# A change to a kernel

A Trainium2 kernel in raw Bass. Each change is traced through the code before it is run; then its result is given, and at the end why.

## The inputs

From the reference program:

~~~python
kernel_name = 'mk_macaron_d2_jaxref_r8_a4b6ee'
~~~

The reference program's inputs, by name, type and shape:

~~~text
L0_attn_x: float32 [8, 512, 128]
L0_attn_ema_out: float32 [128]
L0_attn_logit_decay: float32 []
L0_attn_log_tau: float32 []
L0_attn_log_blend: float32 []
L0_attn_logit_blend_seq: float32 []
L0_ffn_gate_w: float32 [128, 8]
L0_ffn_gate_b: float32 [8]
L0_ffn_w1: float32 [8, 128, 512]
L0_ffn_b1: float32 [8, 512]
L0_ffn_w2: float32 [8, 512, 128]
L0_ffn_b2: float32 [8, 128]
L1_attn_u: float32 [128]
L1_attn_W: float32 [384, 128]
L1_attn_b: float32 [384]
L1_attn_gamma: float32 [128]
L1_attn_beta: float32 [128]
L1_ffn_router_w: float32 [128, 8]
L1_ffn_w0_kernel: float32 [8, 128, 688]
L1_ffn_w1_kernel: float32 [8, 128, 688]
L1_ffn_wo_kernel: float32 [8, 688, 128]
~~~

## The kernel

This version passes the check below. Parts that the changes do not touch are left out, as marked.

~~~python
from contextlib import ExitStack
import concourse.bass as bass
from concourse import mybir
F32 = mybir.dt.float32
F16 = mybir.dt.float16
F32R = mybir.dt.float32r
BF16 = mybir.dt.bfloat16
I32 = mybir.dt.int32
U32 = mybir.dt.uint32
ALU = mybir.AluOpType
ACT = mybir.ActivationFunctionType
AX = mybir.AxisListType.X
P = 128
D = 128
B, T = 8, 512
NT = B * T // P
TPB = T // P
E = 8
LN_EPS = 1e-5
# ... lines 20 to 29 left out
CH = 128
NCH = T // CH
def flat(ap):
    return ap.rearrange("p a b -> p (a b)")
def after(eng, sem, value):
    if not (isinstance(value, int) and value <= 0):
        eng.wait_ge(sem, value)
def twice_each(eng, n, body):
    for u in range(2):
        body(0, u)
    with eng.Fori(1, n) as i:
        for u in range(2):
            body(i, u)
class Chain:
    def __init__(self, eng, sem):
        self.eng, self.sem, self.n = eng, sem, 0
    def __call__(self, instruction):
        self.n += 1
        instruction.then_inc(self.sem, 1)
        self.eng.wait_ge(self.sem, self.n)
class Stage:
    used = []
    def __init__(self, nc, ctx, name):
        self.nc, self.ctx, self.name = nc, ctx, name
    def sb(self, name, shape, dt=F32):
        return self.ctx.enter_context(self.nc.sbuf_tensor(f"{self.name}_{name}", shape, dt))
    def ps(self, name, shape, dt=F32):
        return self.ctx.enter_context(self.nc.psum_tensor(f"{self.name}_{name}", shape, dt))
    def sem(self, name):
        handle = self.nc.alloc_semaphore(f"{self.name}_{name}")
        Stage.used.append(handle)
        return handle
    def block(self):
        return self.ctx.enter_context(self.nc.Block())
def recycle(nc):
    nc.clear_and_free_semaphores(list(Stage.used))
    Stage.used.clear()
    nc.all_engine_barrier()
# ... lines 68 to 74 stand in the diff
        wrows = st.sb("wrows", [P, 3, D])
        scal = st.sb("scal", [P, 8])
        nscal = st.sb("nscal", [P, 8])
        ema = st.sb("ema", [P, 4])
        pt = st.ps("pt", [P, 512])
# ... lines 80 to 86 stand in the diff
        s_sum = st.sem("sum")
        s_act = st.sem("act")
        s_vec = st.sem("vec")
        block = st.block()
        LOADS = 16 * 12
        @block.sync
        def _(sp):
            sp.dma_start(k.X[:, :, :], dram.x.rearrange("b (j p) d -> p (b j) d", p=P)).then_inc(s_load, 16)
            sp.dma_start(k.GW0[:, :], dram.gate_w).then_inc(s_load, 16)
            sp.dma_start(k.RW1[:, :], dram.router_w).then_inc(s_load, 16)
# ... lines 97 to 99 left out
            sp.dma_start(wrows[:, :, :], dram.W.rearrange("(c p) d -> p c d", p=P)).then_inc(s_load, 16)
            with nc.allow_non_contiguous_dma("a few columns of one word"):
                sp.dma_start(ema[:, 0:1], dram.ema.rearrange("(p a) -> p a", a=1)).then_inc(s_load, 16)
                cols = k.COLS[:, :]
                sp.dma_start(cols[:, 0:1], dram.u.rearrange("(p a) -> p a", a=1)).then_inc(s_load, 16)
                sp.dma_start(cols[:, 1:2], dram.gamma.rearrange("(p a) -> p a", a=1)).then_inc(s_load, 16)
                sp.dma_start(cols[:, 2:3], dram.beta.rearrange("(p a) -> p a", a=1)).then_inc(s_load, 16)
                sp.dma_start(cols[:, 3:6], dram.b.rearrange("(c p) -> p c", p=P)).then_inc(s_load, 16)
            sp.wait_ge(s_zero, 1)
            rows = 16 * P
# ... lines 110 to 117 stand in the diff
                act.dma_start(scal[:, n:n + 1], name.rearrange("(a e) -> a e", a=1).to_broadcast([P, 1]))\
                   .then_inc(s_act, 16)
            act.wait_ge(s_act, 48)
            nc.scalar.activation(nscal[:, 0:1], scal[:, 0:1], ACT.Exp).then_inc(s_act, 1)
            nc.scalar.activation(nscal[:, 1:3], scal[:, 1:3], ACT.Exp, scale=-1.0).then_inc(s_act, 1)
            act.wait_ge(s_tr, 1)
            nc.scalar.copy(k.B1T[:, :], pt[:, 0:E * FC0]).then_inc(s_act, 1)
            nc.scalar.copy(k.WT[:, :], pt[:, P:P + 3 * P]).then_inc(s_act, 1)
            act.wait_ge(s_sum, 1)
            nc.scalar.activation(ema[:, 2:3], pe_[:, 0:1], ACT.Sqrt).then_inc(s_act, 1)
        @block.gpsimd
        def _(pool):
            nc.gpsimd.memset(k.IDENT[:, :], 1.0).then_inc(s_iota, 1)
            nc.gpsimd.memset(k.TRIU[:, :], 1.0).then_inc(s_iota, 1)
            nc.gpsimd.memset(k.ONESB[:, :], 1.0).then_inc(s_iota, 1)
# ... lines 133 to 138 stand in the diff
            nc.gpsimd.iota(ids[:, 1, :], pattern=[[0, NT]], base=0, channel_multiplier=1).then_inc(s_iota, 1)
# ... lines 140 to 146 stand in the diff
                                    base=0, pattern=[[1, P]], channel_multiplier=-1).then_inc(s_pool, 1)
            nc.gpsimd.affine_select(out=k.PAST[:, :], in_=k.PAST[:, :], compare_op=ALU.is_gt,
                                    fill=-4.0, base=0, pattern=[[-1, P]], channel_multiplier=1).then_inc(s_pool, 1)
            nc.gpsimd.memset(k.FIRST[0:1, 0:NT:TPB], 0.0).then_inc(s_pool, 1)
            nc.gpsimd.memset(k.RESET[:, 0:E * NT:NT], 0.0).then_inc(s_pool, 1)
        @block.vector
        def _(dve):
            link = Chain(dve, s_vec)
            nc.vector.memset(zeros[:, :], 0.0).then_inc(s_zero, 1)
# ... lines 156 to 173 left out
        def _(pe):
            pe.wait_ge(s_load, LOADS)
            pe.wait_ge(s_pool, 5)
            nc.tensor.transpose(pt[:, 0:E * FC0], bcol[:, :], k.IDENT[0:E * FC0, 0:E * FC0])
            for c in range(3):
                last = nc.tensor.transpose(pt[:, P + c * P:P + (c + 1) * P], wrows[:, c, :], k.IDENT[:, :])
# ... lines 180 to 295 stand in the diff
    link(nc.vector.tensor_reduce(w.m[:, :], L, AX, ALU.max))
    link(nc.vector.tensor_tensor(w.p[:, :, :], L, over(w.m[:, :]), ALU.subtract))
    dve.wait_ge(s_exp, 1)
    link(nc.vector.tensor_reduce(w.m[:, :], w.q[:, :, :], AX, ALU.add))
    link(nc.vector.reciprocal(w.r[:, :], w.m[:, :]))
# ... lines 301 to 309 left out
class Work:
    def __init__(self, st):
        self.p, self.q, self.s = (st.sb(n, [P, NT, E]) for n in "pqs")
        self.m, self.r, self.a, self.b, self.c, self.g = (st.sb("v" + n, [P, NT]) for n in "mrabcg")
def route0(nc, name, k):
    with ExitStack() as ctx:
        st = Stage(nc, ctx, name)
# ... lines 317 to 320 left out
        NB = 4
# ... lines 322 to 326 left out
        s_vec = st.sem("vec")
# ... lines 328 to 330 left out
        s_use = st.sem("use")
        block = st.block()
        @block.scalar
        def _(act):
            act.wait_ge(s_vec, 2)
            nc.scalar.activation(w.q[:, :, :], w.p[:, :, :], ACT.Exp).then_inc(s_exp, 1)
# ... lines 337 to 383 left out
def experts0(nc, name, k, dram, delta):
    with ExitStack() as ctx:
        st = Stage(nc, ctx, name)
# ... lines 387 to 397 left out
        s_tr = st.sem("tr")
        s_xt = st.sem("xt")
# ... lines 400 to 404 left out
        block = st.block()
        @block.sync
        def _(sp):
            def load(i, u):
                e = 2 * i + u
                after(sp, s_dn, e - 1)
                sp.dma_start(w1[u][:, :], dram.w1[bass.ds(e, 1), :, :].rearrange("a d f -> (a d) f"))\
                  .then_inc(s_w[u], 16)
                sp.dma_start(w2[u][:, :, :], dram.w2[bass.ds(e, 1), :, :].rearrange("a (c p) d -> p (a c) d", p=P))\
                  .then_inc(s_w[u], 16)
            twice_each(sp, E // 2, load)
# ... lines 416 to 425 stand in the diff
                                             out_offset=bass.IndirectOffsetOnAxis(ap=k.SLOT_ROW[0:CAP0, 1, e:e + 1],
                                                                                  axis=0),
                                             in_=eo[0:CAP0, e, :], in_offset=None, bounds_check=NT * P - 1,
                                             oob_is_err=False).then_inc(s_sca, 16)
        @block.tensor
        def _(pe):
            pe.wait_ge(s_gat, 16 * E)
            for e in range(E):
                last = nc.tensor.transpose(psX[:, e // 4, (e % 4) * CAP0:(e % 4 + 1) * CAP0], xe[0:CAP0, e, :],
# ... lines 435 to 437 left out
            def expert(i, u):
                e = 2 * i + u
                pe.wait_ge(s_w[u], 32 * (i + 1))
                for c in range(FC0):
                    last = nc.tensor.matmul(psA[u][:, c * CAP0:(c + 1) * CAP0], w1[u][:, c * P:(c + 1) * P],
# ... lines 443 to 448 left out
                for c in range(FC0):
                    last = nc.tensor.matmul(psB[u][0:CAP0, 0:D], hid[u][:, c, :], w2[u][:, c, :],
# ... lines 451 to 454 left out
        def _(act):
            def gelu(i, u):
                e = 2 * i + u
                after(act, s_dn, e - 1)
                act.wait_ge(s_up, e + 1)
                for c in range(FC0):
                    nc.scalar.activation(hid[u][:, c, :], psA[u][:, c * CAP0:(c + 1) * CAP0], ACT.Gelu_apprx_tanh,
                                         bias=k.B1T[:, bass.ds(e * FC0 + c, 1)]).then_inc(s_hid, 1)
            twice_each(act, E // 2, gelu)
        @block.vector
        def _(dve):
            dve.wait_ge(s_tr, 1)
            for h in range(2):
                nc.vector.tensor_copy(xet[:, h * 4 * CAP0:(h + 1) * 4 * CAP0], psX[:, h, 0:4 * CAP0]).then_inc(s_xt, 1)
            def evacuate(i, u):
                e = 2 * i + u
                dve.wait_ge(s_dn, e + 1)
                nc.vector.tensor_copy(eo[0:CAP0, bass.ds(e, 1), :].rearrange("p a d -> p (a d)"),
                                      psB[u][0:CAP0, 0:D]).then_inc(s_eo, 1)
            twice_each(dve, E // 2, evacuate)
# ... lines 475 to 485 stand in the diff
        seq = st.sb("seq", [P, NT])
        fam = st.sb("fam", [P, NT])
        em = st.sb("em", [P, NT])
# ... lines 489 to 612 stand in the diff
        w = Work(st)
# ... lines 614 to 623 left out
        NB = 4
# ... lines 625 to 627 left out
        psM = st.ps("psM", [P, 512])
        s_hot = st.sem("hot")
        s_use = st.sem("use")
        psC = st.ps("psC", [P, 2, NT * E])
        psN = st.ps("psN", [P, 512])
        s_vec = st.sem("vec")
        s_exp = st.sem("exp")
# ... lines 635 to 640 stand in the diff
            nc.scalar.activation(w.q[:, :, :], w.p[:, :, :], ACT.Exp).then_inc(s_exp, 1)
        @block.vector
        def _(dve):
            link = Chain(dve, s_vec)
# ... lines 645 to 718 left out
def experts1(nc, name, k, dram, delta):
    with ExitStack() as ctx:
        st = Stage(nc, ctx, name)
# ... lines 722 to 744 left out
        s_tr = st.sem("tr")
# ... lines 746 to 757 left out
        block = st.block()
# ... lines 759 to 787 left out
        def _(pool):
            def gather(n):
                e, h = n // 2, n % 2
                if n >= 2:
                    pool.wait_ge(s_tr, n - 1)
                for g in range(HALF):
                    col = (h * HALF + g) * E + e
                    nc.gpsimd.indirect_dma_start(
                        out=xe[h][:, g, :], out_offset=None, in_=dram.normed[:, :],
                        in_offset=bass.IndirectOffsetOnAxis(ap=k.SRC_ROW[:, col:col + 1], axis=0))\
                      .then_inc(s_xe[h], 16)
            def scatter(n):
# ... lines 800 to 802 left out
                for g in range(HALF):
                    col = (h * HALF + g) * E + e
                    pool.wait_ge(s_eo, HALF * n + g + 1)
                    nc.gpsimd.indirect_dma_start(
# ... lines 807 to 817 stand in the diff
        @block.tensor
        def _(pe):
            def turn(n, e, h):
                pe.wait_ge(s_xe[h], 16 * HALF * (e + 1))
                after(pe, s_xl, n)
                for g in range(HALF):
                    last = nc.tensor.transpose(psX[:, g * CAP1:(g + 1) * CAP1], xe[h][:, g, :], k.IDENT[:, :])
                last.then_inc(s_tr, 1)
# ... lines 826 to 836 left out
            def turn_back(n):
                pe.wait_ge(s_et, n + 1)
                after(pe, s_eo, HALF * n)
                for g in range(HALF):
                    last = nc.tensor.transpose(psO[:, g * P:(g + 1) * P], eot[:, g * CAP1:(g + 1) * CAP1],
                                               k.IDENT[:, :])
                last.then_inc(s_op, 1)
            def unit(n, e, u, h, last):
# ... lines 845 to 958 left out
def attention1(nc, name, k):
    with ExitStack() as ctx:
        st = Stage(nc, ctx, name)
# ... lines 962 to 965 left out
        S = [st.sb(f"S{u}", [P, CH + 1, B, 3]) for u in range(2)]
        HB = B // 2
# ... lines 968 to 975 left out
        s_tr = st.sem("tr")
        s_x = st.sem("x")
        block = st.block()
        XT = k.XT[:, :].rearrange("p (b t) -> p b t", b=B)
        STEPS = CH + 1
# ... lines 981 to 1048 left out
        def _(dve):
# ... lines 1050 to 1076 left out
            dve.wait_ge(s_tr, NCH)
            for b in range(B):
                add_piece(NCH - 1, b)
def store(nc, k, out, left):
    with ExitStack() as ctx:
        st = Stage(nc, ctx, "store")
        s_out = st.sem("out")
        fold = Fold(nc, st, k, *left) if left is not None else None
        block = st.block()
# ... lines 1086 to 1104 stand in the diff
            u, W, b, gamma, beta, router_w, w0k, w1k, wok, out):
    dram = Names()
    dram.x, dram.ema, dram.log_tau, dram.log_blend, dram.logit_blend_seq = x, ema, log_tau, log_blend, logit_blend_seq
    dram.gate_w, dram.gate_b, dram.w1, dram.b1, dram.w2, dram.b2 = gate_w, gate_b, w1, b1, w2, b2
    dram.u, dram.W, dram.b, dram.gamma, dram.beta = u, W, b, gamma, beta
    dram.router_w, dram.w0k, dram.w1k, dram.wok = router_w, w0k, w1k, wok
    dram.normed = nc.dram_tensor("normed", (B * T, D), F32).ap()
    dram.delta0 = [nc.dram_tensor(f"delta{n}", (B * T, D), F32).ap() for n in range(2)]
    dram.delta1 = [nc.dram_tensor(f"delta_b{n}", (B * T, D), F32).ap() for n in range(2)]
    with ExitStack() as ctx:
# ... lines 1115 to 1125 stand in the diff
        k.ONES = st.sb("ONES", [P, P])
        k.IDENTB = st.sb("IDENTB", [P, P], BF16)
        k.PAST = st.sb("PAST", [P, P], BF16)
        k.FIRST = st.sb("FIRST", [P, NT])
# ... lines 1130 to 1133 left out
        k.GW0 = st.sb("GW0", [P, E])
        k.RW1 = st.sb("RW1", [P, E])
        k.GB0 = st.sb("GB0", [1, NT, E])
# ... lines 1137 to 1139 left out
        k.COLS = st.sb("COLS", [P, 8])
        k.SCAL = st.sb("SCAL", [P, 8])
        k.EMA = st.sb("EMA", [P, 2])
        k.GATE0 = st.sb("GATE0", [P, NT])
        k.SLOT_ROW = st.sb("SLOT_ROW", [P, 2, E], U32)
        k.SRC_ROW = st.sb("SRC_ROW", [P, B * E], U32)
        k.DST_ROW = st.sb("DST_ROW", [P, B * E], U32)
# ... lines 1147 to 1180 stand in the diff
        'L1_attn_u', 'L1_attn_W', 'L1_attn_b', 'L1_attn_gamma', 'L1_attn_beta',
        'L1_ffn_router_w', 'L1_ffn_w0_kernel', 'L1_ffn_w1_kernel', 'L1_ffn_wo_kernel']
_OUT = (B, T, D)
# ... lines 1184 to 1198 left out
~~~

## The check

Each version is built for the chip and then run in the instruction-level simulator with its race detector on. The run must end, and the outputs must be finite and agree with the reference within bounds. A version can fail by a data race, a semaphore race, a deadlock, NaN or inf, wrong values, a read of memory that it has not written, or a refusal by the build. The simulator fills memory that was never written with NaN and refuses most reads of bytes that still belong to an earlier tile.

## Change 1, to the kernel above

~~~diff
--- before.py
+++ after.py
@@ -68,7 +68,7 @@
 def setup(nc, k, dram):
     with ExitStack() as ctx:
         st = Stage(nc, ctx, "set")
-        zeros = st.sb("zeros", [P, 16 * D])
+        zeros = k.ZEROS
         iota = st.sb("iota", [P, E * CAP1], I32)
         ids = st.sb("ids", [P, 3, NT], I32)
         bcol = st.sb("bcol", [E * FC0, P])
@@ -80,7 +80,7 @@
         pe_ = st.ps("pe", [P, 512])
         s_load = st.sem("load")
         s_zero = st.sem("zero")
-        s_zdma = st.sem("zdma")
+        k.s_zeroed = st.sem("zeroed")
         s_pool = st.sem("pool")
         s_iota = st.sem("iota")
         s_tr = st.sem("tr")
@@ -110,8 +110,7 @@
             for y in dram.delta0 + dram.delta1:
                 for n in range(NT // 16):
                     sp.dma_start(y[n * rows:(n + 1) * rows, :].rearrange("(p a) d -> p (a d)", p=P),
-                                 zeros[:, :]).then_inc(s_zdma, 16)
-            sp.wait_ge(s_zdma, 16 * 4 * (NT // 16))
+                                 zeros[:, :]).then_inc(k.s_zeroed, 16)
         @block.scalar
         def _(act):
             for n, name in enumerate((dram.log_tau, dram.log_blend, dram.logit_blend_seq)):
@@ -133,6 +132,7 @@
             nc.gpsimd.memset(k.ONES[:, :], 1.0).then_inc(s_iota, 1)
             nc.gpsimd.memset(k.PAST[:, :], 0.0).then_inc(s_iota, 1)
             nc.gpsimd.memset(k.FIRST[:, :], -4.0).then_inc(s_iota, 1)
+            nc.gpsimd.memset(k.COLS[:, 6:7], LN_EPS).then_inc(s_iota, 1)
             nc.gpsimd.memset(k.RESET[:, :], 1.0).then_inc(s_iota, 1)
             nc.gpsimd.iota(iota[:, :], pattern=[[1, E * CAP1]], base=0, channel_multiplier=0).then_inc(s_iota, 1)
             nc.gpsimd.iota(ids[:, 0, :], pattern=[[1, NT]], base=0, channel_multiplier=0).then_inc(s_iota, 1)
@@ -140,7 +140,7 @@
             nc.gpsimd.iota(ids[:, 2, :], pattern=[[0, NT]], base=1, channel_multiplier=0).then_inc(s_iota, 1)
             for e in range(E):
                 nc.gpsimd.memset(k.RANK[:, e:e + 1], float(E - e)).then_inc(s_iota, 1)
-            pool.wait_ge(s_iota, 11 + E)
+            pool.wait_ge(s_iota, 12 + E)
             nc.gpsimd.affine_select(out=k.IDENT[:, :], in_=k.IDENT[:, :], compare_op=ALU.is_equal, fill=0.0,
                                     base=0, pattern=[[-1, P]], channel_multiplier=1).then_inc(s_pool, 1)
             nc.gpsimd.affine_select(out=k.TRIU[:, :], in_=k.TRIU[:, :], compare_op=ALU.is_ge, fill=0.0,
@@ -180,116 +180,169 @@
             last.then_inc(s_tr, 1)
             pe.wait_ge(s_vec, 3)
             nc.tensor.matmul(pe_[:, 0:1], k.ONES[:, :], ema[:, 1:2], start=True, stop=True).then_inc(s_sum, 1)
-def statistics(nc, dve, link, k, s_bn, fold=None):
-    for t in range(NT):
-        if fold is not None:
-            fold(t)
-        nc.vector.bn_stats(k.BN[:, t, :], k.X[:, t, :]).then_inc(s_bn, 1)
-    dve.wait_ge(s_bn, NT)
-    link(nc.vector.tensor_tensor(k.ST[:, 0, :], k.BN[:, :, 1], k.BN[:, :, 4], ALU.add))
-    link(nc.vector.tensor_tensor(k.ST[:, 1, :], k.BN[:, :, 1], k.BN[:, :, 4], ALU.subtract))
-    link(nc.vector.tensor_tensor(k.ST[:, 2, :], k.BN[:, :, 2], k.BN[:, :, 5], ALU.add))
-    link(nc.vector.tensor_scalar(k.MEAN[:, :], k.ST[:, 0, :], 0.5, None, ALU.mult))
-    link(nc.vector.tensor_tensor(k.ST[:, 0, :], k.ST[:, 1, :], k.ST[:, 1, :], ALU.mult))
-    link(nc.vector.tensor_scalar(k.ST[:, 2, :], k.ST[:, 2, :], 1.0 / D, LN_EPS, ALU.mult, ALU.add))
-    link(nc.vector.scalar_tensor_tensor(out=k.VARE[:, :], in0=k.ST[:, 0, :], scalar=0.25, in1=k.ST[:, 2, :],
-                                        op0=ALU.mult, op1=ALU.add))
+GROUPS = [slice(g * 8, (g + 1) * 8) for g in range(NT // 8)]
+QUADS = 2
+def tiles_of(group):
+    return list(range(NT))[group]
 class Fold:
-    def __init__(self, nc, st, k, delta, gate):
-        self.nc, self.k, self.delta, self.gate = nc, k, delta, gate
+    def __init__(self, nc, st, k, delta, gate, groups=GROUPS):
+        self.nc, self.k, self.delta, self.gate, self.groups = nc, k, delta, gate, groups
         self.y = st.sb("y", [P, NT, D])
-        self.s_y = [st.sem(f"y{q}") for q in range(4)]
+        self.s_y = [st.sem(f"y{g}") for g in range(len(groups))]
         self.s_f = st.sem("f")
     def load(self, sp):
-        n = NT // 4
-        for q in range(4):
-            sp.dma_start(self.y[:, q * n:(q + 1) * n, :],
-                         self.delta[q * n * P:(q + 1) * n * P, :].rearrange("(t p) d -> p t d", p=P))\
-              .then_inc(self.s_y[q], 16)
-    def add(self, dve, t, wait):
+        for g, group in enumerate(self.groups):
+            sp.dma_start(self.y[:, group, :], self.delta.rearrange("(t p) d -> p t d", p=P)[:, group, :])\
+              .then_inc(self.s_y[g], 16)
+    def add(self, dve, g):
+        nc, k, group = self.nc, self.k, self.groups[g]
+        dve.wait_ge(self.s_y[g], 16)
+        if self.gate is None:
+            for q in range(QUADS):
+                quad = slice(group.start + 4 * q * (group.step or 1), group.start + (4 * q + 3) * (group.step or 1) + 1,
+                             group.step)
+                nc.vector.tensor_tensor(k.X[:, quad, :], k.X[:, quad, :], self.y[:, quad, :], ALU.add)\
+                  .then_inc(self.s_f, 4)
+        else:
+            for t in tiles_of(group):
+                nc.vector.scalar_tensor_tensor(out=k.X[:, t, :], in0=self.y[:, t, :], scalar=self.gate[:, t:t + 1],
+                                               in1=k.X[:, t, :], op0=ALU.mult, op1=ALU.add).then_inc(self.s_f, 1)
+class Norm:
+    def __init__(self, nc, st, k, xn, groups=GROUPS, fold=None):
+        self.nc, self.k, self.xn, self.groups, self.fold = nc, k, xn, groups, fold
+        self.s_bn = st.sem("bn")
+        self.s_mv = st.sem("mv")
+        self.s_std = st.sem("std")
+        self.s_rs = st.sem("rs")
+        self.s_nb = st.sem("nb")
+        self.s_xv = st.sem("xv")
+        self.s_xa = st.sem("xa")
+    MV = 7
+    def vector(self, dve):
         nc, k = self.nc, self.k
-        if t % (NT // 4) == 0:
-            dve.wait_ge(self.s_y[t // (NT // 4)], 16)
-        if self.gate is not None:
-            nc.vector.scalar_tensor_tensor(out=k.X[:, t, :], in0=self.y[:, t, :], scalar=self.gate[:, t:t + 1],
-                                           in1=k.X[:, t, :], op0=ALU.mult, op1=ALU.add).then_inc(self.s_f, 1)
-        elif t % TPB == 0:
-            nc.vector.tensor_tensor(k.X[:, t:t + TPB, :], k.X[:, t:t + TPB, :], self.y[:, t:t + TPB, :], ALU.add)\
-              .then_inc(self.s_f, TPB)
-        if wait:
-            dve.wait_ge(self.s_f, t + 1 if self.gate is not None else t - t % TPB + TPB)
-def normalize(nc, name, k, delta=None, gate=None, weights=None, rows=None, keep_t=None, bias=None):
+        for g in range(len(self.groups) + 1):
+            if g < len(self.groups):
+                if self.fold is not None:
+                    self.fold.add(dve, g)
+                for n, t in enumerate(tiles_of(self.groups[g])):
+                    if self.fold is not None and (self.fold.gate is not None or n % 4 == 0):
+                        dve.wait_ge(self.fold.s_f, 8 * g + n + (1 if self.fold.gate is not None else 4))
+                    nc.vector.bn_stats(k.BN[:, t, :], k.X[:, t, :]).then_inc(self.s_bn, 1)
+            if g >= 1:
+                group = self.groups[g - 1]
+                dve.wait_ge(self.s_std, g)
+                nc.vector.reciprocal(k.RSTD[:, group], k.STD[:, group]).then_inc(self.s_rs, 1)
+                dve.wait_ge(self.s_rs, g)
+                for t in tiles_of(group)[0::2]:
+                    nc.vector.tensor_scalar(self.xn[:, t, :], k.X[:, t, :], k.MEAN[:, t:t + 1], k.RSTD[:, t:t + 1],
+                                            ALU.subtract, ALU.mult).then_inc(self.s_xv, 1)
+    def gpsimd(self, pool):
+        nc, k, tt = self.nc, self.k, self.nc.gpsimd.tensor_tensor
+        for g, group in enumerate(self.groups):
+            mean_e, var_e, mean_o, var_o = (k.BN[:, group, i] for i in (1, 2, 4, 5))
+            dif, var, both = k.DIF[:, group], k.VAR[:, group], k.BOTH[:, group]
+            n = self.MV * g
+            pool.wait_ge(self.s_bn, 8 * (g + 1))
+            tt(dif, mean_e, mean_o, ALU.subtract).then_inc(self.s_mv, 1)
+            tt(var, var_e, var_o, ALU.add).then_inc(self.s_mv, 1)
+            tt(both, mean_e, mean_o, ALU.add).then_inc(self.s_mv, 1)
+            pool.wait_ge(self.s_mv, n + 3)
+            tt(dif, dif, dif, ALU.mult).then_inc(self.s_mv, 1)
+            nc.gpsimd.tensor_scalar(k.MEAN[:, group], both, 0.5, None, ALU.mult).then_inc(self.s_mv, 1)
+            pool.wait_ge(self.s_mv, n + 5)
+            nc.gpsimd.tensor_scalar(dif, dif, D / 4.0, None, ALU.mult).then_inc(self.s_mv, 1)
+            pool.wait_ge(self.s_mv, n + 6)
+            tt(var, var, dif, ALU.add).then_inc(self.s_mv, 1)
+            nc.gpsimd.tensor_scalar(both, k.MEAN[:, group], -1.0, None, ALU.mult).then_inc(self.s_nb, 1)
+            pool.wait_ge(self.s_nb, 2 * g + 1)
+            pool.wait_ge(self.s_rs, g + 1)
+            tt(k.NBIAS[:, group], both, k.RSTD[:, group], ALU.mult).then_inc(self.s_nb, 1)
+    def root(self, act, g):
+        group = self.groups[g]
+        act.wait_ge(self.s_mv, self.MV * (g + 1))
+        self.nc.scalar.activation(self.k.STD[:, group], self.k.VAR[:, group], ACT.Sqrt, scale=1.0 / D,
+                                  bias=self.k.COLS[:, 6:7]).then_inc(self.s_std, 1)
+    def odd_tiles(self, act, g):
+        k = self.k
+        act.wait_ge(self.s_nb, 2 * (g + 1))
+        for t in tiles_of(self.groups[g])[1::2]:
+            self.nc.scalar.activation(self.xn[:, t, :], k.X[:, t, :], ACT.Identity, scale=k.RSTD[:, t:t + 1],
+                                      bias=k.NBIAS[:, t:t + 1]).then_inc(self.s_xa, 1)
+    def wait_quad(self, eng, q):
+        eng.wait_ge(self.s_xv, 2 * (q + 1))
+        eng.wait_ge(self.s_xa, 2 * (q + 1))
+def normalize(nc, name, k, delta=None, gate=None, weights=None, rows=None, keep_t=None, bias=None, groups=GROUPS):
     with ExitStack() as ctx:
         st = Stage(nc, ctx, name)
-        xn = st.sb("xn", [P, NT, D])
+        xn = k.xn
         xts = [st.sb(f"xts{u}", [P, T]) for u in range(2)]
         psT = [st.ps(f"psT{u}", [P, T]) for u in range(3)]
-        s_vec = st.sem("vec")
-        s_bn = st.sem("bn")
-        s_std = st.sem("std")
-        s_xn = st.sem("xn")
-        s_store = st.sem("store")
         s_tr = st.sem("tr")
         s_xt = st.sem("xt")
         s_lg = st.sem("lg")
-        fold = Fold(nc, st, k, delta, gate) if delta is not None else None
+        fold = Fold(nc, st, k, delta, gate, groups) if delta is not None else None
+        norm = Norm(nc, st, k, xn, groups, fold)
+        QUADS_ALL = QUADS * len(groups)
+        quads = [tiles_of(g)[4 * q:4 * q + 4] for g in groups for q in range(QUADS)]
         block = st.block()
         @block.vector
         def _(dve):
-            link = Chain(dve, s_vec)
-            statistics(nc, dve, link, k, s_bn, None if fold is None else lambda t: fold.add(dve, t, True))
-            dve.wait_ge(s_std, 1)
-            link(nc.vector.reciprocal(k.RSTD[:, :], k.ST[:, 0, :]))
-            for t in range(NT):
-                nc.vector.tensor_scalar(xn[:, t, :], k.X[:, t, :], k.MEAN[:, t:t + 1], k.RSTD[:, t:t + 1],
-                                        ALU.subtract, ALU.mult).then_inc(s_xn, 1)
+            norm.vector(dve)
+        @block.gpsimd
+        def _(pool):
+            norm.gpsimd(pool)
         @block.scalar
         def _(act):
-            act.wait_ge(s_vec, 7)
-            nc.scalar.activation(k.ST[:, 0, :], k.VARE[:, :], ACT.Sqrt).then_inc(s_std, 1)
-            for b in range(B):
-                if keep_t is None and b >= 2:
-                    act.wait_ge(s_lg, b - 1)
-                act.wait_ge(s_tr, b + 1)
+            def copy(q):
+                if keep_t is None and q >= 2:
+                    act.wait_ge(s_lg, q - 1)
+                act.wait_ge(s_tr, q + 1)
                 if keep_t is None:
-                    nc.scalar.copy(xts[b % 2][:, :], psT[b % 3][:, :]).then_inc(s_xt, 1)
+                    nc.scalar.copy(xts[q % 2][:, :], psT[q % 3][:, :]).then_inc(s_xt, 1)
                 else:
-                    nc.scalar.activation(keep_t[:, b * T:(b + 1) * T], psT[b % 3][:, :], ACT.Identity,
-                                         bias=k.COLS[:, 2:3], scale=k.COLS[:, 1:2]).then_inc(s_xt, 1)
+                    b, ch = quads[q][0] // TPB, quads[q][0] % TPB
+                    nc.scalar.activation(
+                        keep_t[:, :].rearrange("p (b t) -> p b t", b=B)[:, b:b + 4, ch * P:(ch + 1) * P],
+                        psT[q % 3][:, :].rearrange("p (b t) -> p b t", b=4), ACT.Identity,
+                        bias=k.COLS[:, 2:3], scale=k.COLS[:, 1:2]).then_inc(s_xt, 1)
+            norm.root(act, 0)
+            for g in range(len(groups)):
+                norm.odd_tiles(act, g)
+                if g + 1 < len(groups):
+                    norm.root(act, g + 1)
+                for q in range(QUADS * g, QUADS * (g + 1)):
+                    copy(q)
         @block.sync
         def _(sp):
             if fold is not None:
                 fold.load(sp)
             if rows is not None:
-                for b in range(B):
-                    sp.wait_ge(s_xn, TPB * (b + 1))
-                    sp.dma_start(rows[b * T:(b + 1) * T, :].rearrange("(j p) d -> p j d", p=P),
-                                 xn[:, b * TPB:(b + 1) * TPB, :]).then_inc(s_store, 16)
-                sp.wait_ge(s_store, 16 * B)
+                for q in range(QUADS_ALL):
+                    norm.wait_quad(sp, q)
+                    sp.dma_start(rows[q * T:(q + 1) * T, :].rearrange("(j p) d -> p j d", p=P),
+                                 xn[:, q * TPB:(q + 1) * TPB, :]).then_inc(k.s_rows, 16)
         @block.tensor
         def _(pe):
             if bias is not None:
                 nc.tensor.matmul(k.psL[:, 0:NT * E], k.ONES[0:1, :], bias, start=True, stop=False,
                                  skip_group_check=True)
-            def logits(b):
-                pe.wait_ge(s_xt, b + 1)
-                for j in range(TPB):
-                    t = b * TPB + j
-                    last = nc.tensor.matmul(k.psL[:, t * E:(t + 1) * E], xts[b % 2][:, j * P:(j + 1) * P],
+            def logits(q):
+                pe.wait_ge(s_xt, q + 1)
+                for j, t in enumerate(quads[q]):
+                    last = nc.tensor.matmul(k.psL[:, t * E:(t + 1) * E], xts[q % 2][:, j * P:(j + 1) * P],
                                             weights, start=bias is None, stop=True, skip_group_check=True)
                 last.then_inc(s_lg, 1)
-            for b in range(B):
-                pe.wait_ge(s_xn, TPB * (b + 1))
-                if b >= 3:
-                    pe.wait_ge(s_xt, b - 2)
-                for j in range(TPB):
-                    last = nc.tensor.transpose(psT[b % 3][:, j * P:(j + 1) * P], xn[:, b * TPB + j, :],
-                                               k.IDENT[:, :])
+            for q in range(QUADS_ALL):
+                norm.wait_quad(pe, q)
+                if q >= 3:
+                    pe.wait_ge(s_xt, q - 2)
+                for j, t in enumerate(quads[q]):
+                    last = nc.tensor.transpose(psT[q % 3][:, j * P:(j + 1) * P], xn[:, t, :], k.IDENT[:, :])
                 last.then_inc(s_tr, 1)
-                if weights is not None and b >= 1:
-                    logits(b - 1)
+                if weights is not None and q >= 1:
+                    logits(q - 1)
             if weights is not None:
-                logits(B - 1)
+                logits(QUADS_ALL - 1)
 def softmax_over_experts(nc, dve, link, k, w, s_exp):
     L = k.psL[:, 0:NT * E].rearrange("p (t e) -> p t e", e=E)
     over = lambda v: v.unsqueeze(2).to_broadcast([P, NT, E])
@@ -416,10 +469,12 @@
             sp.wait_ge(s_sca, 16 * E)
         @block.gpsimd
         def _(pool):
+            pool.wait_ge(k.s_rows, 16 * B)
             for e in range(E):
                 nc.gpsimd.indirect_dma_start(out=xe[0:CAP0, e, :], out_offset=None, in_=dram.normed[:, :],
                                              in_offset=bass.IndirectOffsetOnAxis(ap=k.SLOT_ROW[0:CAP0, 0, e:e + 1],
                                                                                  axis=0)).then_inc(s_gat, 16)
+            pool.wait_ge(k.s_zeroed, 16 * 4 * (NT // 16))
             for e in range(E):
                 pool.wait_ge(s_eo, e + 1)
                 nc.gpsimd.indirect_dma_start(out=delta[:, :],
@@ -475,11 +530,10 @@
 def attention0(nc, name, k, delta, gate):
     with ExitStack() as ctx:
         st = Stage(nc, ctx, name)
-        xns = [st.sb(f"xns{u}", [P, TPB, D]) for u in range(2)]
-        gos = [st.sb(f"gos{u}", [P, TPB, D]) for u in range(2)]
-        sq = st.sb("sq", [P, TPB, D])
+        xn = st.sb("xn", [P, NT, D])
         go = st.sb("go", [P, NT, D])
-        ons = [st.sb(f"ons{u}", [P, TPB, D]) for u in range(2)]
+        on = st.sb("on", [P, NT, D])
+        sq = st.sb("sq", [P, 2, D])
         ont = [st.sb(f"ont{u}", [P, T]) for u in range(2)]
         ss = st.sb("ss", [P, NT])
         rn = st.sb("rn", [P, NT])
@@ -489,124 +543,165 @@
         att = st.sb("att", [P, NT])
         psT = [st.ps(f"psT{u}", [P, T]) for u in range(2)]
         psM = [st.ps(f"psM{j}", [P, T]) for j in range(TPB)]
-        psE = st.ps("psE", [P, 512])
-        s_vec = st.sem("vec")
-        s_std = st.sem("std")
-        s_xn = st.sem("xn")
+        psE = [st.ps(f"psE{h}", [P, 512]) for h in range(2)]
         s_go = st.sem("go")
-        s_sq = st.sem("sq")
         s_ss = st.sem("ss")
-        s_cp = st.sem("cp")
         s_nrm = st.sem("nrm")
+        s_rn = st.sem("rn")
         s_on = st.sem("on")
         s_tr = st.sem("tr")
         s_ot = st.sem("ot")
         s_sim = st.sem("sim")
         s_max = st.sem("max")
+        s_vec = st.sem("vec")
         s_nov = st.sem("nov")
         s_x = st.sem("x")
-        s_bn = st.sem("bn")
+        STEPS = 5
+        PARTS = [range(0, 2), range(2, B)]
+        cols = [slice(p[0] * TPB, (p[-1] + 1) * TPB) for p in PARTS]
+        halves = [slice(h * NT // 2, (h + 1) * NT // 2) for h in range(2)]
         fold = Fold(nc, st, k, delta, gate)
+        norm = Norm(nc, st, k, xn, GROUPS, fold)
         block = st.block()
         @block.sync
         def _(sp):
             fold.load(sp)
+        @block.gpsimd
+        def _(pool):
+            norm.gpsimd(pool)
         @block.vector
         def _(dve):
+            norm.vector(dve)
+            def inverse(n):
+                dve.wait_ge(s_nrm, n + 1)
+                nc.vector.tensor_scalar(rn[:, cols[n]], rn[:, cols[n]], 1e-12, None, ALU.max).then_inc(s_rn, 1)
+                dve.wait_ge(s_rn, 2 * n + 1)
+                nc.vector.reciprocal(rn[:, cols[n]], rn[:, cols[n]]).then_inc(s_rn, 1)
+            def largest(b):
+                for t in range(b * TPB, (b + 1) * TPB):
+                    dve.wait_ge(s_sim, t + 1)
+                    nc.vector.tensor_reduce(seq[:, t:t + 1], psM[t % TPB][:, 0:(t % TPB + 1) * P], AX, ALU.max)\
+                      .then_inc(s_max, 1)
             link = Chain(dve, s_vec)
-            statistics(nc, dve, link, k, s_bn, lambda t: fold.add(dve, t, True))
-            dve.wait_ge(s_std, 1)
-            link(nc.vector.reciprocal(k.RSTD[:, :], k.ST[:, 0, :]))
-            def norm(i, u):
-                b = 2 * i + u
-                after(dve, s_go, b - 1)
-                for j in range(TPB):
-                    t = b * TPB + j
-                    nc.vector.tensor_scalar(xns[u][:, j, :], k.X[:, t, :], k.MEAN[:, bass.ds(t, 1)],
-                                            k.RSTD[:, bass.ds(t, 1)], ALU.subtract, ALU.mult).then_inc(s_xn, 1)
-                dve.wait_ge(s_go, b + 1)
-                after(dve, s_ss, b)
-                nc.vector.tensor_tensor(sq[:, :, :], gos[u][:, :, :], gos[u][:, :, :], ALU.mult).then_inc(s_sq, 1)
-                dve.wait_ge(s_sq, b + 1)
-                nc.vector.tensor_reduce(ss[:, bass.ds(b * TPB, TPB)], sq[:, :, :], AX, ALU.add).then_inc(s_ss, 1)
-            twice_each(dve, B // 2, norm)
-            dve.wait_ge(s_nrm, 1)
-            link(nc.vector.tensor_scalar(rn[:, :], rn[:, :], 1e-12, None, ALU.max))
-            link(nc.vector.reciprocal(rn[:, :], rn[:, :]))
-            dve.wait_ge(s_cp, B)
-            def similar(i, u):
-                b = 2 * i + u
-                after(dve, s_tr, b - 1)
-                for j in range(TPB):
-                    t = b * TPB + j
-                    nc.vector.tensor_scalar(ons[u][:, j, :], go[:, t, :], rn[:, bass.ds(t, 1)], None,
-                                            ALU.mult).then_inc(s_on, 1)
-                for j in range(TPB):
-                    dve.wait_ge(s_sim, b * TPB + j + 1)
-                    nc.vector.tensor_reduce(seq[:, bass.ds(b * TPB + j, 1)], psM[j][:, 0:(j + 1) * P], AX, ALU.max)\
-                      .then_inc(s_max, 1)
-            twice_each(dve, B // 2, similar)
-            dve.wait_ge(s_max, NT)
-            link(nc.vector.tensor_copy(em[:, :], psE[:, 0:NT]))
-            link(nc.vector.tensor_tensor(fam[:, :], em[:, :], k.FIRST[:, :], ALU.add))
-            link(nc.vector.tensor_tensor(seq[:, :], seq[:, :], fam[:, :], ALU.max))
-            link(nc.vector.tensor_scalar(fam[:, :], em[:, :], k.SCAL[:, 4:5], None, ALU.mult))
-            link(nc.vector.scalar_tensor_tensor(out=fam[:, :], in0=seq[:, :], scalar=k.SCAL[:, 2:3], in1=fam[:, :],
-                                                op0=ALU.mult, op1=ALU.add))
-            dve.wait_ge(s_nov, 1)
-            link(nc.vector.tensor_scalar(att[:, :], att[:, :], k.SCAL[:, 1:2], k.SCAL[:, 3:4], ALU.mult, ALU.add))
-            with dve.Fori(0, NT // 8) as i:
-                for u in range(8):
-                    t = i * 8 + u
-                    nc.vector.scalar_tensor_tensor(out=k.X[:, t, :], in0=go[:, t, :], scalar=att[:, bass.ds(t, 1)],
-                                                   in1=k.X[:, t, :], op0=ALU.mult, op1=ALU.add).then_inc(s_x, 1)
+            def familiar(h):
+                c = halves[h]
+                dve.wait_ge(s_max, NT // 2 * (h + 1))
+                link(nc.vector.tensor_tensor(fam[:, c], psE[h][:, c], k.FIRST[:, c], ALU.add))
+                link(nc.vector.tensor_tensor(seq[:, c], seq[:, c], fam[:, c], ALU.max))
+                link(nc.vector.tensor_scalar(em[:, c], psE[h][:, c], k.SCAL[:, 4:5], None, ALU.mult))
+                link(nc.vector.scalar_tensor_tensor(out=fam[:, c], in0=seq[:, c], scalar=k.SCAL[:, 2:3],
+                                                    in1=em[:, c], op0=ALU.mult, op1=ALU.add))
+            def attended(h):
+                c = halves[h]
+                dve.wait_ge(s_nov, h + 1)
+                link(nc.vector.tensor_scalar(att[:, c], att[:, c], k.SCAL[:, 1:2], k.SCAL[:, 3:4], ALU.mult, ALU.add))
+            def add(t):
+                nc.vector.scalar_tensor_tensor(out=k.X[:, t, :], in0=go[:, t, :], scalar=att[:, t:t + 1],
+                                               in1=k.X[:, t, :], op0=ALU.mult, op1=ALU.add).then_inc(s_x, 1)
+            inverse(0)
+            largest(0)
+            inverse(1)
+            for b in range(1, B):
+                largest(b)
+                if b == B // 2 - 1:
+                    familiar(0)
+                if b == B // 2:
+                    attended(0)
+                if b >= B // 2 and b < B - 1:
+                    for t in range((b - B // 2) * 6, min((b - B // 2 + 1) * 6, NT // 2)):
+                        add(t)
+            familiar(1)
+            attended(1)
+            for t in range(NT // 2, NT):
+                add(t)
         @block.scalar
         def _(act):
-            act.wait_ge(s_vec, 7)
-            nc.scalar.activation(k.ST[:, 0, :], k.VARE[:, :], ACT.Sqrt).then_inc(s_std, 1)
-            def gelu(i, u):
-                b = 2 * i + u
-                after(act, s_cp, b - 1)
-                after(act, s_sq, b - 1)
-                act.wait_ge(s_xn, TPB * (b + 1))
-                nc.scalar.activation(gos[u][:, :, :], xns[u][:, :, :], ACT.Gelu_apprx_tanh).then_inc(s_go, 1)
-            twice_each(act, B // 2, gelu)
-            act.wait_ge(s_ss, B)
-            nc.scalar.activation(rn[:, :], ss[:, :], ACT.Sqrt).then_inc(s_nrm, 1)
-            def turned(i, u):
-                b = 2 * i + u
-                after(act, s_sim, (b - 1) * TPB)
+            def gelu(b):
+                norm.wait_quad(act, b)
+                nc.scalar.activation(go[:, b * TPB:(b + 1) * TPB, :], xn[:, b * TPB:(b + 1) * TPB, :],
+                                     ACT.Gelu_apprx_tanh).then_inc(s_go, 1)
+            def length(b):
+                act.wait_ge(s_go, b + 1)
+                for t in range(b * TPB, (b + 1) * TPB):
+                    if t >= 2:
+                        act.wait_ge(s_ss, t - 1)
+                    nc.scalar.activation(sq[:, t % 2, :], go[:, t, :], ACT.Square, accum_out=ss[:, t:t + 1])\
+                      .then_inc(s_ss, 1)
+            def root(n):
+                act.wait_ge(s_ss, cols[n].stop)
+                nc.scalar.activation(rn[:, cols[n]], ss[:, cols[n]], ACT.Sqrt).then_inc(s_nrm, 1)
+            def unit(b):
+                for t in range(b * TPB, (b + 1) * TPB):
+                    nc.scalar.activation(on[:, t, :], go[:, t, :], ACT.Identity, scale=rn[:, t:t + 1])\
+                      .then_inc(s_on, 1)
+            def turned(b):
+                if b >= 2:
+                    act.wait_ge(s_sim, (b - 1) * TPB)
                 act.wait_ge(s_tr, b + 1)
-                nc.scalar.copy(ont[u][:, :], psT[u][:, :]).then_inc(s_ot, 1)
-            twice_each(act, B // 2, turned)
-            act.wait_ge(s_vec, 15)
-            nc.scalar.activation(att[:, :], fam[:, :], ACT.Exp, scale=k.SCAL[:, 0:1]).then_inc(s_nov, 1)
-        @block.gpsimd
-        def _(pool):
-            def copy(i, u):
-                b = 2 * i + u
-                pool.wait_ge(s_go, b + 1)
-                nc.gpsimd.tensor_copy(go[:, bass.ds(b * TPB, TPB), :], gos[u][:, :, :]).then_inc(s_cp, 1)
-            twice_each(pool, B // 2, copy)
+                nc.scalar.copy(ont[b % 2][:, :], psT[b % 2][:, :]).then_inc(s_ot, 1)
+            norm.root(act, 0)
+            for g in range(len(GROUPS)):
+                norm.odd_tiles(act, g)
+                if g + 1 < len(GROUPS):
+                    norm.root(act, g + 1)
+            gelu(0)
+            gelu(1)
+            length(0)
+            length(1)
+            root(0)
+            gelu(2)
+            act.wait_ge(s_rn, 2)
+            unit(0)
+            gelu(3)
+            unit(1)
+            turned(0)
+            length(2)
+            length(3)
+            for b in range(4, B):
+                gelu(b)
+                if b == 5:
+                    turned(1)
+                if b >= 5:
+                    length(b - 1)
+            length(B - 1)
+            root(1)
+            act.wait_ge(s_rn, 4)
+            for b in range(2, B + 1):
+                if b < B:
+                    unit(b)
+                if b >= 3:
+                    turned(b - 1)
+                if b == 6:
+                    act.wait_ge(s_vec, STEPS - 1)
+                    nc.scalar.activation(att[:, halves[0]], fam[:, halves[0]], ACT.Exp, scale=k.SCAL[:, 0:1])\
+                      .then_inc(s_nov, 1)
+            act.wait_ge(s_vec, 2 * STEPS - 1)
+            nc.scalar.activation(att[:, halves[1]], fam[:, halves[1]], ACT.Exp, scale=k.SCAL[:, 0:1])\
+              .then_inc(s_nov, 1)
         @block.tensor
         def _(pe):
-            def batch(i, u):
-                b = 2 * i + u
+            def turn(b):
                 pe.wait_ge(s_on, TPB * (b + 1))
-                after(pe, s_ot, b - 1)
+                if b >= 2:
+                    pe.wait_ge(s_ot, b - 1)
                 for j in range(TPB):
-                    last = nc.tensor.transpose(psT[u][:, j * P:(j + 1) * P], ons[u][:, j, :], k.IDENT[:, :])
+                    last = nc.tensor.transpose(psT[b % 2][:, j * P:(j + 1) * P], on[:, b * TPB + j, :],
+                                               k.IDENT[:, :])
                 last.then_inc(s_tr, 1)
+            turn(0)
+            for b in range(B):
+                if b + 1 < B:
+                    turn(b + 1)
                 pe.wait_ge(s_ot, b + 1)
                 for j in range(TPB):
-                    n = (j + 1) * P
-                    after(pe, s_max, (b - 1) * TPB + j + 1)
-                    mine = ont[u][:, j * P:(j + 1) * P]
-                    nc.tensor.matmul(psM[j][:, 0:n], mine, ont[u][:, 0:n], start=True, stop=False)
+                    t, n = b * TPB + j, (j + 1) * P
+                    if b >= 1:
+                        pe.wait_ge(s_max, t - TPB + 1)
+                    mine = ont[b % 2][:, j * P:(j + 1) * P]
+                    nc.tensor.matmul(psM[j][:, 0:n], mine, ont[b % 2][:, 0:n], start=True, stop=False)
                     nc.tensor.matmul(psM[j][:, n - P:n], k.IDENTB[:, :], k.PAST[:, :], start=False, stop=True)
-                    nc.tensor.matmul(psE[:, bass.ds(b * TPB + j, 1)], mine, k.EMA[:, 0:1], start=True, stop=True,
+                    nc.tensor.matmul(psE[t // (NT // 2)][:, t:t + 1], mine, k.EMA[:, 0:1], start=True, stop=True,
                                      skip_group_check=True).then_inc(s_sim, 1)
-            twice_each(pe, B // 2, batch)
 def route1(nc, name, k):
     with ExitStack() as ctx:
         st = Stage(nc, ctx, name)
@@ -635,6 +730,9 @@
         s_cnt = st.sem("cnt")
         block = st.block()
         over = lambda v: v.unsqueeze(2).to_broadcast([P, NT, E])
+        @block.sync
+        def _(sp):
+            sp.wait_ge(k.s_rows, 16 * B)
         @block.scalar
         def _(act):
             act.wait_ge(s_vec, 2)
@@ -807,11 +905,13 @@
                         out=delta[:, :], out_offset=bass.IndirectOffsetOnAxis(ap=k.DST_ROW[:, col:col + 1], axis=0),
                         in_=eo[h][:, g, :], in_offset=None, bounds_check=B * T - 1, oob_is_err=False,
                         compute_op=ALU.add).then_inc(s_sc[h], 16)
-            gather(0)
-            gather(1)
+            AHEAD = 4
+            pool.wait_ge(k.s_rows, 16 * B)
+            for n in range(AHEAD):
+                gather(n)
             for n in range(2 * E):
-                if n + 2 < 2 * E:
-                    gather(n + 2)
+                if n + AHEAD < 2 * E:
+                    gather(n + AHEAD)
                 scatter(n)
             for h in range(2):
                 pool.wait_ge(s_sc[h], 16 * HALF * E)
@@ -1086,19 +1186,18 @@
         @block.vector
         def _(dve):
             if fold is not None:
-                for t in range(NT):
-                    fold.add(dve, t, False)
+                for g in range(len(GROUPS)):
+                    fold.add(dve, g)
         @block.sync
         def _(sp):
             if fold is not None:
                 fold.load(sp)
-            n = NT // 4
             o = out.rearrange("b (j p) d -> p (b j) d", p=P)
-            for q in range(4):
+            for g, group in enumerate(GROUPS):
                 if fold is not None:
-                    sp.wait_ge(fold.s_f, n * (q + 1))
-                sp.dma_start(o[:, n * q:n * (q + 1), :], k.X[:, n * q:n * (q + 1), :]).then_inc(s_out, 16)
-            sp.wait_ge(s_out, 64)
+                    sp.wait_ge(fold.s_f, 8 * (g + 1))
+                sp.dma_start(o[:, group, :], k.X[:, group, :]).then_inc(s_out, 16)
+            sp.wait_ge(s_out, 16 * len(GROUPS))
 class Names:
     pass
 def macaron(nc, x, ema, log_tau, log_blend, logit_blend_seq, gate_w, gate_b, w1, b1, w2, b2,
@@ -1115,11 +1214,10 @@
         st = Stage(nc, ctx, "k")
         k = Names()
         k.X = st.sb("X", [P, NT, D])
+        k.ZEROS = st.sb("ZEROS", [P, 16 * D])
         k.BN = st.sb("BN", [P, NT, 6])
-        k.ST = st.sb("ST", [P, 3, NT])
-        k.MEAN = st.sb("MEAN", [P, NT])
-        k.VARE = st.sb("VARE", [P, NT])
-        k.RSTD = st.sb("RSTD", [P, NT])
+        k.MEAN, k.DIF, k.VAR, k.BOTH, k.STD, k.RSTD, k.NBIAS = (
+            st.sb(n, [P, NT]) for n in ("MEAN", "DIF", "VAR", "BOTH", "STD", "RSTD", "NBIAS"))
         k.IDENT = st.sb("IDENT", [P, P])
         k.TRIU = st.sb("TRIU", [P, P], BF16)
         k.ONESB = st.sb("ONESB", [P, P], BF16)
@@ -1147,34 +1245,44 @@
         k.SGATE = st.sb("SGATE", [P, B * E])
         def ffn0(n, **kw):
             with ExitStack() as own:
-                k.psL = Stage(nc, own, f"f0{n}").ps("psL", [P, 512])
-                normalize(nc, f"n0{n}", k, weights=k.GW0[:, :], rows=dram.normed, bias=flat(k.GB0[0:1, :, :]), **kw)
-                route0(nc, f"r0{n}", k)
-            experts0(nc, f"e0{n}", k, dram, dram.delta0[n])
+                held = Stage(nc, own, f"f0{n}")
+                k.s_rows = held.sem("rows")
+                with ExitStack() as routing:
+                    k.psL = Stage(nc, routing, f"l0{n}").ps("psL", [P, 512])
+                    k.xn = held.sb("xn", [P, NT, D])
+                    normalize(nc, f"n0{n}", k, weights=k.GW0[:, :], rows=dram.normed,
+                              bias=flat(k.GB0[0:1, :, :]), **kw)
+                    route0(nc, f"r0{n}", k)
+                experts0(nc, f"e0{n}", k, dram, dram.delta0[n])
         def ffn1(n, **kw):
             with ExitStack() as own:
-                k.psL = Stage(nc, own, f"f1{n}").ps("psL", [P, 512])
-                normalize(nc, f"n1{n}", k, weights=k.RW1[:, :], rows=dram.normed, **kw)
-                route1(nc, f"r1{n}", k)
-            experts1(nc, f"e1{n}", k, dram, dram.delta1[n])
+                held = Stage(nc, own, f"f1{n}")
+                k.s_rows = held.sem("rows")
+                with ExitStack() as routing:
+                    k.psL = Stage(nc, routing, f"l1{n}").ps("psL", [P, 512])
+                    k.xn = Stage(nc, routing, f"x1{n}").sb("xn", [P, NT, D])
+                    normalize(nc, f"n1{n}", k, weights=k.RW1[:, :], rows=dram.normed, **kw)
+                    route1(nc, f"r1{n}", k)
+                experts1(nc, f"e1{n}", k, dram, dram.delta1[n])
         def attn1(**kw):
             with ExitStack() as own:
-                k.XT = Stage(nc, own, "t1").sb("XT", [P, B * T])
-                normalize(nc, "n2", k, keep_t=k.XT, **kw)
+                held = Stage(nc, own, "t1")
+                k.XT = held.sb("XT", [P, B * T])
+                k.xn = held.sb("xn", [P, NT, D])
+                normalize(nc, "n2", k, keep_t=k.XT, groups=[slice(ch, NT, TPB) for ch in range(TPB)], **kw)
                 attention1(nc, "a1", k)
         d0, d1, g0 = dram.delta0, dram.delta1, k.GATE0
         stages = [
             lambda: ffn0(0), lambda: attention0(nc, "a0", k, d0[0], g0), lambda: ffn0(1),
             lambda: ffn1(0, delta=d0[1], gate=g0), lambda: attn1(delta=d1[0]), lambda: ffn1(1),
         ]
-        left = [(d0[0], g0), None, (d0[1], g0), (d1[0], None), None, (d1[1], None)]
         Stage.used.clear()
         setup(nc, k, dram)
         for n, s in enumerate(stages[:STAGES]):
             if n in (3, 5):
                 recycle(nc)
             s()
-        store(nc, k, out, left[STAGES - 1])
+        store(nc, k, out, [(d0[0], g0), None, (d0[1], g0), (d1[0], None), None, (d1[1], None)][STAGES - 1])
 STAGES = 6
 _INS = ['L0_attn_x', 'L0_attn_ema_out', 'L0_attn_log_tau', 'L0_attn_log_blend', 'L0_attn_logit_blend_seq',
         'L0_ffn_gate_w', 'L0_ffn_gate_b', 'L0_ffn_w1', 'L0_ffn_b1', 'L0_ffn_w2', 'L0_ffn_b2',
~~~

### Trace

**Step 1. Inventory.**
- Setup: `zeros` becomes `k.ZEROS` (8 KiB per partition). `s_zdma` becomes `k.s_zeroed`, and its wait in setup is gone. A memset of `k.COLS[:, 6:7]` is added, and the pool's wait is 12 + E.
- `statistics` goes. `GROUPS` (four groups of 8 tiles), a new `Fold` and `Norm` arrive. `normalize` uses `k.xn` and works in quads of 4 tiles.
- `experts0`: waits on `k.s_rows` and `k.s_zeroed`.
- `attention0`: whole `xn`, `go`, `on`; `psE` in two banks; statically unrolled.
- `route1`: sync waits `k.s_rows`. `experts1`: `AHEAD = 4`.
- `store`: groups. `macaron`: new buffers and lifetimes.

**Step 2. Zero stores.** Eight DMAs (4 tensors, NT//16 = 2) give 128. The pool in `experts0` waits 16·4·2 = 128, the full count, before its first scatter. Could the source bytes be reused in flight? `k.ZEROS` belongs to the outer stage, and no printed line writes it after `wait_ge(s_zero, 1)`. `delta1` is covered too, since the same 128 includes it. `recycle` at n = 3 clears the semaphore after that wait, so no increment is outstanding.

**Step 3. Setup count.** Memsets IDENT, TRIU, ONESB, ONES, PAST, FIRST, COLS, RESET make 8, and iotas make 4: 12, plus E for RANK. The wait matches. The DMA to COLS writes columns 0 to 5 only, so column 6 is disjoint. A vector wait on `s_iota` in lines 156 to 173, if any, is left out.

**Step 4. Statistics arithmetic.** Are the variances right? `var` sums the two M2 values, `dif² · D/4` is the between-halves term with 64 elements each, and Sqrt uses scale 1/D with bias `COLS[:, 6:7]` = LN_EPS. This equals the old value, eps included. NBIAS = −MEAN·RSTD, so Identity gives (x − mean)·rstd.

**Step 5. Pool counts.** Per group `s_mv` rises by 3, then 2, 1, 1 = 7. The waits n+3, n+5, n+6 cover every dependency among the instructions that raise `s_mv`. Overwriting `both` with −MEAN comes after n+5, so its earlier reader is finished. Could group 1's increments satisfy a wait meant for group 0? The pool first waits `s_rs >= 1`, which needs `s_std` 1, which needs `s_mv` 7. That orders them. `s_nb` goes 1, 2 per group.

**Step 6. Norm liveness.** Vector trip 0: add and `bn_stats` of group 0. Trip 1: group 1 statistics, then `s_std >= 1` from `root(0)`, which needs only `s_mv` 7. It then raises `s_rs` to 1; the pool writes NBIAS; `odd_tiles(0)` passes `s_nb >= 2`; `root(1)` needs group 1 statistics, already issued. Trip 4 waits `s_std` 4 from `root(3)`. No cycle. MEAN reaches the vector engine through `s_mv` and `s_std`.

**Step 7. Fold.** Gated: 8 increments per group, wait 8g+n+1. Ungated: two quads with 4 each, waits 8g+4 and 8g+8. Strided group ch = 1: quad 0 is slice(1, 14, 4) = 1, 5, 9, 13; quad 1 is slice(17, 30, 4) = 17, 21, 25, 29. These are the group's 8 tiles.

**Step 8. Quads.** Each quad holds 2 even-position and 2 odd-position tiles, so `2 * (q + 1)` on both semaphores is exact. `psT[q % 3]` at q = 3 waits `s_xt >= 1`; `xts[q % 2]` at q = 2 waits `s_lg >= 1`. For attn1, quad 1 begins at tile 16: b = 4, ch = 0, destination `b:b+4`. This agrees with its tiles.

**Step 9. Rows and lifetimes.** Eight row DMAs give 128. In ffn0 `xn` is on `own` through `experts0`, whose pool waits 128 before gathering. In ffn1 `xn` closes with `routing`, but route1's sync waits 128 inside its block, so no DMA still reads those bytes. `psL` closes before the experts and before attention0.

**Step 10. attention0 banks.** psT 2 + psM 4 + psE 2 = 8 banks, exactly the capacity. Vector reads `psE[0]` after `s_max >= 16`, hence after `s_sim` 16; later matmuls write `psE[1]`. Bank separation therefore holds. psM[j] reuse waits `t - TPB + 1`, the reduction of that bank.

**Step 11. attention0 order.** Scalar: lengths 0 and 1 bring `s_ss` to 8, root(0), then `s_rn` 2, units 0 and 1, turned(0), turned(1). Vector: largest(0) needs turned(0) only, then inverse(1) needs root(1), which needs `s_ss` 32 and nothing from vector. Trip b = 3: turned(2) needs `s_sim` 4 and `s_tr` 3, with `s_on` 12 already given. Trip b = 6: turned(5) needs `s_sim` 16 and `s_tr` 6, then `s_vec` 4 after familiar(0), which follows largest(3). Vector's attended(0) follows largest(4), whose matmuls need `s_ot` 5, already raised at b = 5. The last Exp waits 9 = 4 + 1 + 4. The adds cover 0–5, 6–11, 12–15, then 16–31. `sq` slot t%2 waits `s_ss >= t - 1`, meaning t − 2 is finished. Whenever X is overwritten, scalar's readers finished before `s_nov`, because gelu waited on `s_xa`.

**Step 12. experts1.** `gather(4)` now waits `s_tr >= 3` before `scatter(0)`. Does turn(2) need scatter(0)? The printed turn waits on `s_xe` and `s_xl` only. With two `eo` buffers, reuse of slot 0 comes at unit 2's evacuation, later than turn(2). Even turn_back(1)'s `s_eo` wait needs only evacuation 0. In the middle, turn(n+2) needs at most scatter(n−2). `gather(2)` still waits for turn(0), so `xe[0]` is not overwritten early. The PE unit order and the waits in lines 800 to 802 are left out.

**Step 13. Space and names.** Attention0's four 16 KiB buffers plus X and ZEROS reach about 88 KiB before small items, far from 208 KiB. The full totals for attention1 and experts1 cannot be formed. `k.ST` and `k.VARE` have no printed remaining reader. Store waits 8(g+1) and 64 at the end.

**Step 14. Weighing.** No printed line yields a fault. The riskiest new access is the in-flight read of `xn` by the row stores, closed by `sp.wait_ge(k.s_rows, 16 * B)` in route1 and the pool wait in `experts0`. Next is the deeper gather, whose dependency points backwards. The residual risk lies in unseen waits and in space. The forecast is a pass.

Verdict before the run: it passes the check (chance of passing: 77 in 100).

### Result

The version passed the check.

## Why change 1 passed

A near version failed with a data race:

~~~text
PsumBankConflict: PSUM bank conflict (core 0): DVE READ(a0_psE) and the earlier PE WRITE(a0_psE) both use PSUM bank 6, partitions 0-31, and nothing orders them: the earlier instruction is PE instruction #489 and engine DVE is only synchronized with PE instructions through #476.
Prior Instruction I-1915 :  PE Matmult out=[dt.float32@a0_psE_set+18:[[512, 128], [1, 1]]] in=[dt.float32@k_EMA_set:[[2, 128], [1, 1]], dt.float32@a0_ont0_set+256:[[512, 128], [1, 128]]] start_tensor_calc=True stop_tensor_calc=True tile_size=(128, 128) tile_position=(0, 0)  update:S[a0_sim]++1
[cut]
~~~

From that version to this one:

~~~diff
--- before.py
+++ after.py
@@ -544,5 +544,5 @@
         psT = [st.ps(f"psT{u}", [P, T]) for u in range(2)]
         psM = [st.ps(f"psM{j}", [P, T]) for j in range(TPB)]
-        psE = st.ps("psE", [P, 512])
+        psE = [st.ps(f"psE{h}", [P, 512]) for h in range(2)]
         s_go = st.sem("go")
         s_ss = st.sem("ss")
@@ -587,7 +587,7 @@
                 c = halves[h]
                 dve.wait_ge(s_max, NT // 2 * (h + 1))
-                link(nc.vector.tensor_tensor(fam[:, c], psE[:, c], k.FIRST[:, c], ALU.add))
+                link(nc.vector.tensor_tensor(fam[:, c], psE[h][:, c], k.FIRST[:, c], ALU.add))
                 link(nc.vector.tensor_tensor(seq[:, c], seq[:, c], fam[:, c], ALU.max))
-                link(nc.vector.tensor_scalar(em[:, c], psE[:, c], k.SCAL[:, 4:5], None, ALU.mult))
+                link(nc.vector.tensor_scalar(em[:, c], psE[h][:, c], k.SCAL[:, 4:5], None, ALU.mult))
                 link(nc.vector.scalar_tensor_tensor(out=fam[:, c], in0=seq[:, c], scalar=k.SCAL[:, 2:3],
                                                     in1=em[:, c], op0=ALU.mult, op1=ALU.add))
@@ -701,5 +701,5 @@
                     nc.tensor.matmul(psM[j][:, 0:n], mine, ont[b % 2][:, 0:n], start=True, stop=False)
                     nc.tensor.matmul(psM[j][:, n - P:n], k.IDENTB[:, :], k.PAST[:, :], start=False, stop=True)
-                    nc.tensor.matmul(psE[:, t:t + 1], mine, k.EMA[:, 0:1], start=True, stop=True,
+                    nc.tensor.matmul(psE[t // (NT // 2)][:, t:t + 1], mine, k.EMA[:, 0:1], start=True, stop=True,
                                      skip_group_check=True).then_inc(s_sim, 1)
 def route1(nc, name, k):
@@ -1284,5 +1284,5 @@
             s()
         store(nc, k, out, [(d0[0], g0), None, (d0[1], g0), (d1[0], None), None, (d1[1], None)][STAGES - 1])
-STAGES = 2
+STAGES = 6
 _INS = ['L0_attn_x', 'L0_attn_ema_out', 'L0_attn_log_tau', 'L0_attn_log_blend', 'L0_attn_logit_blend_seq',
         'L0_ffn_gate_w', 'L0_ffn_gate_b', 'L0_ffn_w1', 'L0_ffn_b1', 'L0_ffn_w2', 'L0_ffn_b2',
~~~

The easiest place to break is `familiar(0)` in `attention0`. It reads the EMA products of tiles 0–15 while TensorE is already working on batch 4. Its wait, `dve.wait_ge(s_max, NT // 2 * (h + 1))`, gives 16, and that orders only the matmuls through tile 15.

The near version kept all 32 columns in one `psE`. Its message names a write at `a0_psE_set+18`, which is tile 18: b = 4, j = 2, matching `a0_ont0_set+256`. VectorE was synchronized through PE #476. Four transposes of `turn(5)` and three matmuls each for tiles 16, 17 and 18 give 476 + 4 + 9 = 489, the id named. TensorE's own wait for tile 18 is `s_max` 15, so nothing holds that write behind the read. Columns 0–15 and column 18 are disjoint, yet both are in bank 6.

The deciding rule is in the message and in the Trainium skill's PSUM page: two engines on one bank and quadrant must be ordered, whatever the addresses.

In the passing version `psE[t // (NT // 2)][:, t:t + 1]` sends tiles 16–31 to a second bank, and the read uses `psE[h][:, c]`. For h = 1 the wait is 32, after the last write. Two psT, four psM and two psE banks fill all eight.

The trace in hindsight. The forecast was right. Step 10 decided it: bank 0 of the pair is read after `s_sim` 16, and later tiles write the other bank.

Step 11 has two false phrases, both harmless. "largest(0) needs turned(0) only": TensorE issues `turn(1)` before batch 0, so `s_on` 8 from `unit(1)` is needed too. "nothing from vector": scalar reaches root(1) past `act.wait_ge(s_rn, 2)` and the `s_xv` waits in `wait_quad`, all met by vector work issued earlier.

Step 12's claims on unit order and the two `eo` buffers rest on left-out lines, as does step 3's vector wait. The pass settles for the simulator the doubts on gather depth, space in `attention1` and `experts1`, and those unseen waits. Chip behaviour: not run.

To carry over. When a kernel starts reading part of a PSUM tile while TensorE still fills other columns, compare the reader's wait with every later write to the same bank and quadrant, and check that the split puts the later columns in another bank.
